# A change to a kernel

A Trainium2 kernel in Tile for eight cores. Each change is traced through the code before it is run; then its result is given, and at the end why.

## The inputs

From the reference program:

~~~python
kernel_name = 'mk_seq_preln_d1_jaxref_r8_88239e'
~~~

The reference program's inputs, by name, type and shape, before any split over the cores:

~~~text
L0_attn_x: bfloat16 [4, 1024, 128]
L0_attn_Wq: bfloat16 [128, 128]
L0_attn_bq: bfloat16 [128]
L0_attn_Wk: bfloat16 [128, 128]
L0_attn_bk: bfloat16 [128]
L0_attn_Wv: bfloat16 [128, 128]
L0_attn_bv: bfloat16 [128]
L0_attn_Wo: bfloat16 [128, 128]
L0_attn_bo: bfloat16 [128]
L0_ffn_ew: bfloat16 [6, 3]
L0_ffn_act_w: bfloat16 [6]
L0_ffn_We: bfloat16 [20, 128, 128]
L0_ffn_be: bfloat16 [20, 128]
L0_ffn_Wq: bfloat16 [6, 128, 128]
L0_ffn_Wk: bfloat16 [6, 128, 128]
L0_ffn_Wv: bfloat16 [6, 128, 128]
L0_ffn_Wo: bfloat16 [6, 128, 128]
L0_ffn_ln_g: bfloat16 [128]
L0_ffn_ln_b: bfloat16 [128]
~~~

## The kernel

This version passes the check below.

~~~python
from contextlib import ExitStack
import concourse.bass as bass
from concourse import mybir
from concourse.masks import make_identity
F32 = mybir.dt.float32
BF = mybir.dt.bfloat16
AF = mybir.ActivationFunctionType
ALU = mybir.AluOpType
AX = mybir.AxisListType
N_NODE = 6
EQ, EK, EV, IK, IV = [], [], [], [], []
_l = 0
for _c in range(N_NODE):
    _n = min(_c + 1, 5)
    EQ.append(_l + _n - 1)
    EK.append(_l)
    EV.append(_l + _n // 2)
    IK.append(_c - _n)
    IV.append(_c - _n + _n // 2)
    _l += _n
R_BQ, R_BV, R_BO, R_G, R_B = 20, 21, 22, 23, 24
NVEC = 25
def input_shard_spec():
    return {"L0_attn_x": (("core_a", "core_b"), None, None)}
def kernel(tc, ins, outs):
    nc = tc.nc
    out = outs[0]
    x = ins["L0_attn_x"]
    pid = nc.partition_id()
    half = pid % 2
    partner = (pid // 2) * 2 + (1 - half)
    with ExitStack() as es:
        const = es.enter_context(tc.sbuf_pool(name="const", bufs=1))
        wk = es.enter_context(tc.sbuf_pool(name="wk", bufs=2))
        ptp = es.enter_context(tc.sbuf_pool(name="ptp", bufs=6))
        psS = es.enter_context(tc.psum_pool(name="psS", bufs=2))
        psT = es.enter_context(tc.psum_pool(name="psT", bufs=2))
        psA = es.enter_context(tc.psum_pool(name="psA", bufs=1))
        psM = es.enter_context(tc.psum_pool(name="psM", bufs=1))
        rx = {}
        for key in ("x", 0, 1, 2, "f"):
            for h in range(2):
                rx[key, h] = const.tile([128, 8, 256], BF, name=f"rx{key}_{h}")
        keys = list(rx)
        cc = es.enter_context(
            tc.collective(
                replica_groups=[list(range(8))],
                shared_outs=[rx[k][:] for k in keys],
                sems=len(keys),
            )
        )
        sem = dict(zip(keys, cc.sems))
        xo = const.tile([128, 4, 128], BF, name="xo")
        xt = const.tile([128, 4, 128], BF, name="xt")
        for tile_, hf in ((xo, half), (xt, 1 - half)):
            nc.sync.dma_start(
                out=tile_[:], in_=x[0, bass.ds(hf * 512, 512), :].rearrange("(t p) d -> p t d", p=128)
            )
        w0 = const.tile([128, 4, 128], BF, name="w0")
        for i, n in enumerate(("Wq", "Wk", "Wv", "Wo")):
            nc.scalar.dma_start(out=w0[:, i, :], in_=ins["L0_attn_" + n][:, :])
        vec = const.tile([NVEC, 128], BF, name="vec")
        nc.sync.dma_start(out=vec[0:20, :], in_=ins["L0_ffn_be"][:, :])
        for r, n in (
            (R_BQ, "L0_attn_bq"),
            (R_BV, "L0_attn_bv"),
            (R_BO, "L0_attn_bo"),
            (R_G, "L0_ffn_ln_g"),
            (R_B, "L0_ffn_ln_b"),
        ):
            nc.sync.dma_start(out=vec[r : r + 1, :], in_=ins[n][:].unsqueeze(0))
        sc = const.tile([1, 24], BF, name="sc")
        nc.sync.dma_start(out=sc[:, 0:18], in_=ins["L0_ffn_ew"][:, :].flatten().unsqueeze(0))
        nc.sync.dma_start(out=sc[:, 18:24], in_=ins["L0_ffn_act_w"][:].unsqueeze(0))
        We = const.tile([128, 20, 128], BF, name="We")
        nc.sync.dma_start(out=We[:], in_=ins["L0_ffn_We"][:, :, :].rearrange("e i o -> i e o"))
        WF = {}
        for n in ("Wq", "Wk", "Wv", "Wo"):
            WF[n] = const.tile([128, 6, 128], BF, name="F" + n)
            nc.sync.dma_start(out=WF[n][:], in_=ins["L0_ffn_" + n][:, :, :].rearrange("c i o -> i c o"))
        es.enter_context(
            tc.manual_schedule(
                engines={
                    mybir.EngineType.PE,
                    mybir.EngineType.Activation,
                    mybir.EngineType.DVE,
                    mybir.EngineType.Pool,
                }
            )
        )
        def evac(o, i, bias=None, eng="a"):
            if eng == "v":
                if bias is None:
                    nc.vector.tensor_copy(o, i)
                else:
                    nc.vector.tensor_scalar(o, i, bias, None, op0=ALU.add)
            elif bias is None:
                nc.scalar.activation(o, i, AF.Copy)
            else:
                nc.scalar.activation(o, i, AF.Identity, bias=bias)
        ident = const.tile([128, 128], BF, name="ident")
        make_identity(nc, ident[:])
        mhalf = const.tile([128, 8], F32, name="mhalf")
        nc.gpsimd.memset(mhalf[:], -0.5)
        ones = const.tile([1, 128], BF, name="ones")
        nc.vector.memset(ones[:], 1.0)
        idv = ident[:].rearrange("p (j r) -> p j r", j=4)
        kone, mx = {}, {}
        WQ0 = const.tile([128, 16, 32], BF, name="WQ0")
        WK0 = const.tile([128, 16, 32], BF, name="WK0")
        IQ0 = const.tile([128, 16, 32], BF, name="IQ0")
        WVO0 = const.tile([128, 2, 128], BF, name="WVO0")
        nc.gpsimd.memset(WK0[:], 0.0)
        nc.gpsimd.memset(WQ0[:], 0.0)
        nc.gpsimd.memset(IQ0[:], 0.0)
        nc.gpsimd.tensor_copy(IQ0[:, :, 0:8], ident[:].rearrange("p (h d) -> p h d", d=8))
        def norm_stats(src_list, eps, n):
            mv = wk.tile([128, n, 2], F32, name="mv", tag=f"mv{n}")
            for i, s in enumerate(src_list):
                st = wk.tile([128, 6], F32, name="st", tag="st", bufs=4)
                nc.vector.bn_stats(st[:], s)
                nc.vector.bn_aggr(mv[:, i, :], st[:])
            ve = wk.tile([128, n], F32, name="ve", tag=f"ve{n}")
            nc.gpsimd.tensor_scalar(ve[:], mv[:, :, 1], eps, None, op0=ALU.add)
            rs = wk.tile([128, n], F32, name="rs", tag=f"rs{n}")
            nc.gpsimd.tensor_tensor(rs[:], ve[:], mhalf[:, 0:n], op=ALU.pow)
            return mv, rs
        def pmt(shape, dt=F32):
            return psM.tile(shape, dt, name="pm")
        pt = pmt([128, 512], BF)
        for i in range(4):
            nc.tensor.transpose(pt[:, i * 128 : (i + 1) * 128], w0[:, i, :], ident[:])
        evac(WK0[:, :, 0:8], pt[:, 128:256].rearrange("p (h d) -> p h d", d=8))
        evac(WQ0[:, :, 0:8], pt[:, 0:128].rearrange("p (h d) -> p h d", d=8))
        evac(WVO0[:], pt[:, 256:512].rearrange("p (a d) -> p a d", a=2))
        WQ0f = WQ0[:].rearrange("p h r -> p (h r)")
        WK0f = WK0[:].rearrange("p h r -> p (h r)")
        IQ0f = IQ0[:].rearrange("p h r -> p (h r)")
        hT = [const.tile([128, 512], BF, name=f"hT{s}") for s in range(2)]
        sts = [norm_stats([src[:, t, :] for t in range(4)], 1e-5, 4) for src in (xo, xt)]
        kone[8] = const.tile([128, 1], F32, name="kone8")
        nc.vector.tensor_reduce(out=kone[8][:], in_=idv[:, :, 8:10], axis=AX.XY, op=ALU.add)
        for s, src in ((0, xo), (1, xt)):
            mv, rs = sts[s]
            hb = wk.tile([128, 4, 128], BF, name="hb")
            pt = psS.tile([128, 512], BF, name="S")
            for t in range(4):
                nc.vector.tensor_scalar(
                    hb[:, t, :], src[:, t, :], mv[:, t, 0:1], rs[:, t : t + 1], op0=ALU.subtract, op1=ALU.mult
                )
                nc.tensor.transpose(pt[:, t * 128 : (t + 1) * 128], hb[:, t, :], ident[:])
            evac(hT[s][:], pt[:])
        vT = const.tile([128, NVEC], BF, name="vT")
        bQ0 = const.tile([128, 4], F32, name="bQ0")
        scb = const.tile([128, 24], F32, name="scb")
        bcs = const.tile([128, 3, 128], F32, name="bcs")
        xb = const.tile([128, 4, 128], F32, name="xb")
        pv = psA.tile([128, NVEC + 1], BF, name="acc")
        nc.tensor.transpose(pv[:, 0:NVEC], vec[:], ident[0:NVEC, 0:NVEC])
        evac(vT[:], pv[:, 0:NVEC], eng="v")
        pb = psA.tile([128, 32], F32, name="acc")
        for g in range(4):
            nc.tensor.matmul(
                pb[:, g : g + 1], IQ0f[:, g * 128 : (g + 1) * 128], vT[:, R_BQ : R_BQ + 1], start=True, stop=True
            )
        nc.tensor.matmul(pb[:, 4:28], ones[:], sc[:], start=True, stop=True)
        evac(bQ0[:], pb[:, 0:4], eng="v")
        evac(scb[:], pb[:, 4:28], eng="v")
        events = []
        def at(t, fn, *a, **k):
            events.append((t, len(events), fn, a, k))
        def run_events():
            for t, _, fn, a, k in sorted(events, key=lambda e: e[:2]):
                fn(*a, **k)
            events.clear()
        def make_k(KT, g, s, WK, src, dk, eng="a"):
            pk = pmt([128, 512])
            nc.tensor.matmul(pk[:], WK[:, g * 128 : (g + 1) * 128], src, start=True, stop=True)
            evac(KT[:, g, s * 512 : (s + 1) * 512], pk[:], bias=kone[dk][:], eng=eng)
        def make_v(V, s, H, dk, WV, src, eng="a"):
            pk = pmt([128, 4, H, dk])
            for t in range(4):
                nc.tensor.matmul(
                    pk[:, t, :, :].rearrange("p h d -> p (h d)"), src[:, t * 128 : (t + 1) * 128], WV, start=True, stop=True
                )
            evac(V[:, 4 * s : 4 * s + 4, :, 0:dk], pk[:], eng=eng)
        class Unit:
            def __init__(self, dk, G, scale, WQ, bQ, src, KT, V):
                self.dk, self.G, self.scale, self.WQ, self.bQ, self.src = dk, G, scale, WQ, bQ, src
                self.KT, self.V = KT, V
                self.QT, self.QM, self.m2, self.nm = {}, {}, {}, {}
                self.PT, self.acc = {}, {}
                self.ctx = None
            def q(self, gs, eng="a"):
                pq = pmt([128, len(gs), 256])
                for i, g in enumerate(gs):
                    nc.tensor.matmul(pq[:, i, :], self.WQ[:, g * 128 : (g + 1) * 128], self.src(), start=True, stop=True)
                for i, g in enumerate(gs):
                    self.QT[g] = wk.tile([128, 256], BF, name="QT", tag="QT", bufs=6)
                    evac(self.QT[g][:], pq[:, i, :], bias=self.bQ[:, g : g + 1], eng=eng)
            def s_step(self, g, qt, j, kh):
                dk = self.dk
                if g not in self.m2:
                    self.m2[g] = wk.tile([128, 2, 4, 2], F32, name="m2", tag="m2", bufs=3)
                S = psS.tile([128, 512], F32, name="S")
                nc.tensor.matmul(
                    S[:],
                    self.QT[g][32 * j : 32 * j + dk, qt * 128 : (qt + 1) * 128],
                    self.KT[32 * j : 32 * j + dk, g, kh * 512 : (kh + 1) * 512],
                    start=True,
                    stop=True,
                    tile_position=(32 * j, 0),
                )
                nc.vector.reduce_max(self.m2[g][:, qt, j, kh : kh + 1], S[:], axis=AX.X)
            def fin_max(self, g):
                dk = self.dk
                nm = wk.tile([128, 2, 4], F32, name="nm")
                nc.vector.tensor_reduce(out=nm[:], in_=self.m2[g][:], axis=AX.X, op=ALU.max, negate=True)
                M = mx[dk, g % 2]
                nc.vector.tensor_copy(M[:, :, :, dk], nm[:])
                nc.vector.tensor_tensor(out=M[:, :, :, dk + 1], in0=nm[:], in1=M[:, :, :, dk], op=ALU.subtract)
            def qm(self, g):
                M = mx[self.dk, g % 2]
                pq = pmt([128, 256])
                src = self.src()
                for qt in range(2):
                    qs = slice(qt * 128, (qt + 1) * 128)
                    nc.tensor.matmul(pq[:, qs], self.WQ[:, g * 128 : (g + 1) * 128], src[:, qs], start=True, stop=False)
                    nc.tensor.matmul(
                        pq[:, qs], M[:, qt, :, :].rearrange("p j r -> p (j r)"), ident[:], start=False, stop=True
                    )
                self.QM[g] = wk.tile([128, 256], BF, name="QM")
                evac(self.QM[g][:], pq[:], bias=self.bQ[:, g : g + 1])
            def e_step(self, g, k):
                dk = self.dk
                pr, kq = divmod(k, 4)
                if kq == 0:
                    self.PT[g, pr] = ptp.tile([128, 2, 8, 256], BF, name="PT")
                ST = psT.tile([128, 2, 512], F32, name="ST")
                for kk in range(2):
                    for jj in range(2):
                        j = 2 * pr + jj
                        kt = 2 * kq + kk
                        nc.tensor.matmul(
                            ST[:, jj, kk * 256 : (kk + 1) * 256],
                            self.KT[32 * j : 32 * j + dk + 2, g, kt * 128 : (kt + 1) * 128],
                            self.QM[g][32 * j : 32 * j + dk + 2, :],
                            start=True,
                            stop=True,
                            tile_position=(32 * j, 0),
                        )
                nc.scalar.activation(
                    self.PT[g, pr][:, :, 2 * kq : 2 * kq + 2, :],
                    ST[:].rearrange("p j (k q) -> p j k q", k=2),
                    AF.Exp,
                    scale=self.scale,
                )
            def pv(self, g, pr):
                acc = psA.tile([128, 2, 2, self.dk + 1], F32, name="acc")
                self.acc[g, pr] = acc
                h0 = 4 * g + 2 * pr
                PT = self.PT[g, pr]
                for qt in range(2):
                    for jj in range(2):
                        for kt in range(8):
                            nc.tensor.matmul(
                                acc[:, qt, jj, :],
                                PT[:, jj, kt, qt * 128 : (qt + 1) * 128],
                                self.V[:, kt, h0 + jj, :],
                                start=(kt == 0),
                                stop=(kt == 7),
                            )
            def norm(self, g, pr):
                dk = self.dk
                acc = self.acc[g, pr]
                if self.ctx is None:
                    self.ctx = wk.tile([128, 2, 4 * self.G, dk], BF, name="ctx", tag="ctx")
                h0 = 4 * g + 2 * pr
                rc = wk.tile([128, 2, 2, 1], F32, name="rc")
                nc.vector.reciprocal(rc[:], acc[:, :, :, dk : dk + 1])
                nc.vector.tensor_tensor(
                    out=self.ctx[:, :, h0 : h0 + 2, :],
                    in0=acc[:, :, :, 0:dk],
                    in1=rc[:].to_broadcast([128, 2, 2, dk]),
                    op=ALU.mult,
                )
            def cT_(self):
                pc = pmt([128, 256], BF)
                for qt in range(2):
                    nc.tensor.transpose(
                        pc[:, qt * 128 : (qt + 1) * 128],
                        self.ctx[:, qt, :, :].rearrange("p h d -> p (h d)"),
                        ident[:],
                    )
                self.cT = wk.tile([128, 256], BF, name="cT")
                evac(self.cT[:], pc[:])
            def plan(self, T0, tails, pv_shift=lambda g, pr: 0, khmajor=False):
                for g in range(self.G):
                    t0 = T0 + 16 * g
                    order = [(qt, j, kh) for qt in range(2) for j in range(4) for kh in range(2)]
                    if khmajor:
                        order.sort(key=lambda o: o[2])
                    for i, o in enumerate(order):
                        at(t0 + i, self.s_step, g, *o)
                    at(t0 + 15.2, self.fin_max, g)
                    at(t0 + 17.5, self.qm, g)
                    for k in range(8):
                        at(t0 + 19 + 2 * k, self.e_step, g, k)
                    for pr in range(2):
                        t = t0 + 29 + 6 * pr + pv_shift(g, pr)
                        at(t, self.pv, g, pr)
                        at(t + 2.2, self.norm, g, pr)
                last = T0 + 16 * (self.G - 1)
                at(last + 38.5, self.cT_)
                tails(last)
        KT0 = const.tile([128, 4, 1024], BF, name="KT0")
        V0 = const.tile([128, 8, 16, 9], BF, name="V0")
        x1 = const.tile([128, 4, 128], F32, name="x1")
        x1b = const.tile([128, 4, 128], F32, name="x1b")
        nT = {}
        for c in range(-1, 5):
            w = 2 if c <= 2 else 1
            nT[c] = [const.tile([128, w, 256], BF, name=f"n{c+1}_{h}") for h in range(2)]
        def nsrc(c, h):
            return nT[c][h][:].rearrange("p a q -> p (a q)")
        def send(key, h, src):
            cc.remote_dma_broadcast_einops(rx[key, h][:], src, remote_sem=sem[key, h], repeat="R p f -> S p R f")
        def receive(key, h, dst):
            cc.wait_inc(sem[key, h], 16, acquire=[rx[key, h][:]])
            nc.gpsimd.tensor_copy(dst, rx[key, h][:, bass.ds(partner, 1), :].rearrange("p r f -> p (r f)"))
        def bias_rows():
            pbo = pmt([128, 3, 128])
            nc.tensor.matmul(
                pbo[:, 0, :], vT[:, R_BV : R_BV + 1].to_broadcast([128, 128]), WVO0[:, 1, :], start=True, stop=False
            )
            for i, r in enumerate((R_BO, R_G, R_B)):
                nc.tensor.matmul(
                    pbo[:, i, :],
                    ident[0:NVEC, r : r + 1].to_broadcast([NVEC, 128]),
                    vec[:],
                    start=(i > 0),
                    stop=True,
                )
            evac(bcs[:], pbo[:])
            nc.gpsimd.tensor_tensor(xb[:], bcs[:, 0:1, :].to_broadcast([128, 4, 128]), xo[:], op=ALU.add)
        def setup_pool():
            for i in range(2):
                mx[8, i] = const.tile([128, 2, 4, 32], BF, name=f"mx8_{i}")
                nc.gpsimd.memset(mx[8, i][:], 0.0)
            nc.gpsimd.memset(V0[:, :, :, 8:9], 1.0)
            for i in range(2):
                mx[16, i] = const.tile([128, 2, 4, 32], BF, name=f"mx16_{i}")
                nc.gpsimd.memset(mx[16, i][:], 0.0)
        setup_pool()
        kone[16] = const.tile([128, 1], F32, name="kone16")
        def kone16():
            nc.vector.tensor_reduce(out=kone[16][:], in_=idv[:, :, 16:18], axis=AX.XY, op=ALU.add)
        at(20.3, kone16)
        U0 = [
            Unit(8, 4, 8 ** -0.5, WQ0f, bQ0, (lambda h=h: hT[0][:, h * 256 : (h + 1) * 256]), KT0, V0) for h in range(2)
        ]
        at(-10, make_k, KT0, 0, 0, WK0f, hT[0][:], 8)
        at(-9, U0[0].q, [0, 1], eng="v")
        at(-8, make_k, KT0, 0, 1, WK0f, hT[1][:], 8)
        at(2.5, make_k, KT0, 1, 0, WK0f, hT[0][:], 8)
        at(4.5, make_k, KT0, 1, 1, WK0f, hT[1][:], 8)
        at(6.5, make_v, V0, 0, 16, 8, WVO0[:, 0, :], hT[0])
        at(8.5, make_v, V0, 1, 16, 8, WVO0[:, 0, :], hT[1])
        at(10.5, U0[0].q, [2, 3])
        at(12.5, make_k, KT0, 2, 0, WK0f, hT[0][:], 8)
        at(14.5, make_k, KT0, 2, 1, WK0f, hT[1][:], 8)
        at(22.5, bias_rows)
        at(25.5, make_k, KT0, 3, 0, WK0f, hT[0][:], 8)
        at(28.5, make_k, KT0, 3, 1, WK0f, hT[1][:], 8)
        at(54.5, U0[1].q, [0, 1])
        at(57.5, U0[1].q, [2, 3])
        def l0_out(h):
            po = pmt([128, 2, 128])
            for qt in range(2):
                nc.tensor.matmul(po[:, qt, :], U0[h].cT[:, qt * 128 : (qt + 1) * 128], WVO0[:, 1, :], start=True, stop=True)
            xs = x1[:, 2 * h : 2 * h + 2, :]
            nc.vector.tensor_tensor(out=xs, in0=po[:], in1=xb[:, 2 * h : 2 * h + 2, :], op=ALU.add)
            U0[h].st = norm_stats([x1[:, 2 * h + t, :] for t in range(2)], 1e-5, 2)
        def l0_nb(h):
            mv, rs = U0[h].st
            U0[h].nb = wk.tile([128, 2, 128], BF, name="nb")
            for t in range(2):
                nc.vector.tensor_scalar(
                    U0[h].nb[:, t, :], x1[:, 2 * h + t, :], mv[:, t, 0:1], rs[:, t : t + 1], op0=ALU.subtract, op1=ALU.mult
                )
        def l0_send(h):
            pc = pmt([128, 256], BF)
            for t in range(2):
                nc.tensor.transpose(pc[:, t * 128 : (t + 1) * 128], U0[h].nb[:, t, :], ident[:])
            evac(nT[-1][h][:, 0, :], pc[:])
            send("x", h, nT[-1][h][:, 0, :])
        for h in range(2):
            def tails(last, h=h):
                at(last + 40.6, l0_out, h)
                at(last + 43.5, l0_nb, h)
                at(last + 45, l0_send, h)
                at(last + 45 + (8 if h == 0 else 0.1), receive, "x", h, nT[-1][h][:, 1, :])
            U0[h].plan(64 * h, tails)
        W = [dict() for _ in range(N_NODE)]
        def prep_pool(c):
            w = W[c]
            w["WeS"] = const.tile([128, 3, 128], BF, name=f"WeS{c}")
            for i, e in enumerate((EQ[c], EK[c], EV[c])):
                nc.gpsimd.tensor_scalar(
                    w["WeS"][:, i, :], We[:, e, :], scb[:, 3 * c + i : 3 * c + i + 1], None, op0=ALU.mult
                )
            w["Wo"] = const.tile([128, 128], BF, name=f"WoS{c}")
            nc.gpsimd.tensor_scalar(w["Wo"][:], WF["Wo"][:, c, :], scb[:, 18 + c : 19 + c], None, op0=ALU.mult)
            w["sl"] = wk.tile([128, 2, 8, 32], BF, name="sl")
            nc.gpsimd.memset(w["sl"][:], 0.0)
            for i, n in enumerate(("Wq", "Wk")):
                nc.gpsimd.tensor_copy(w["sl"][:, i, :, 0:16], WF[n][:, c, :].rearrange("p (h d) -> p h d", d=16))
            w["bes"] = wk.tile([128, 2], BF, name="bes")
            for i, (e, k) in enumerate(((EQ[c], 3 * c), (EV[c], 3 * c + 2))):
                nc.gpsimd.tensor_scalar(w["bes"][:, i : i + 1], vT[:, e : e + 1], scb[:, k : k + 1], None, op0=ALU.mult)
        def prep1(c):
            w = W[c]
            pw = pmt([128, 3, 128], BF)
            for i in range(3):
                nc.tensor.transpose(pw[:, i, :], w["WeS"][:, i, :], ident[:])
            w["WeT"] = wk.tile([128, 3, 128], BF, name="WeT")
            evac(w["WeT"][:], pw[:])
        def prep2(c):
            w = W[c]
            pw = pmt([128, 2, 256])
            for i in range(2):
                nc.tensor.matmul(
                    pw[:, i, :], w["WeT"][:, i, :], w["sl"][:, i, :, :].rearrange("p h r -> p (h r)"), start=True, stop=True
                )
            w["QK"] = const.tile([128, 2, 256], BF, name=f"WQK{c}")
            evac(w["QK"][:], pw[:])
        def prep3(c):
            w = W[c]
            pw = pmt([128, 132])
            nc.tensor.matmul(pw[:, 0:128], w["WeT"][:, 2, :], WF["Wv"][:, c, :], start=True, stop=True)
            for g in range(2):
                nc.tensor.matmul(
                    pw[:, 128 + g : 129 + g],
                    w["sl"][:, 0, 4 * g : 4 * g + 4, :].rearrange("p h r -> p (h r)"),
                    w["bes"][:, 0:1],
                    start=True,
                    stop=True,
                )
            nc.tensor.matmul(pw[:, 130:131], WF["Wv"][:, c, :], w["bes"][:, 1:2], start=True, stop=True)
            w["V"] = const.tile([128, 128], BF, name=f"WV{c}")
            evac(w["V"][:], pw[:, 0:128])
            w["bQ"] = const.tile([128, 2], F32, name=f"bQn{c}")
            evac(w["bQ"][:], pw[:, 128:130])
            w["tv"] = wk.tile([128, 1], BF, name="tv")
            evac(w["tv"][:], pw[:, 130:131])
        def prep4(c):
            w = W[c]
            pw = pmt([128, 1])
            nc.tensor.matmul(pw[:], w["Wo"][:], w["tv"][:], start=True, stop=True)
            w["bN"] = const.tile([128, 1], F32, name=f"bN{c}")
            nc.vector.tensor_tensor(out=w["bN"][:], in0=pw[:], in1=w["bes"][:, 0:1], op=ALU.add)
        b5r = const.tile([1, 128], BF, name="b5r")
        def prep5():
            b5 = const.tile([128, 2], BF, name="b5")
            nc.vector.tensor_copy(b5[:, 0:1], W[5]["bN"][:])
            p5 = pmt([1, 128], BF)
            nc.tensor.transpose(p5[:], b5[:, 0:1], ident[:])
            evac(b5r[:], p5[:], eng="v")
        slots = [
            16 * n + o
            for n in range(2, 8)
            for o in ((4, 6, 8, 10, 12, 14) if n not in (3, 5) else ((4, 12, 14) if n == 3 else (14,)))
        ]
        for c in range(N_NODE):
            base = slots[4 * c : 4 * c + 4]
            at(base[0] - 14, prep_pool, c)
            for t, f in zip(base, (prep1, prep2, prep3, prep4)):
                at(t, f, c)
        at(slots[24], prep5)
        at(124, lambda: nc.gpsimd.tensor_tensor(x1b[:, 0:2, :], x1[:, 0:2, :], bcs[:, 2:3, :].to_broadcast([128, 2, 128]), op=ALU.add))
        KTs = [const.tile([128, 2, 1024], BF, name=f"KT_{i}") for i in range(2)]
        Vs = []
        for i in range(2):
            v = const.tile([128, 8, 8, 17], BF, name=f"V_{i}")
            Vs.append(v)
        def vones():
            for v in Vs:
                nc.gpsimd.memset(v[:, :, :, 16:17], 1.0)
        at(40, vones)
        fin = const.tile([128, 4, 128], BF, name="fin")
        def nk(c, g, s):
            make_k(KTs[c % 2], g, s, W[c]["QK"][:, 1, :], nsrc(IK[c], s), 16)
        def nv(c, s):
            make_v(Vs[c % 2], s, 8, 16, W[c]["V"][:], nsrc(IV[c], s))
        class Lazy:
            def __init__(self, f):
                self.f = f
            def __getitem__(self, k):
                return self.f()[k]
        UN = {}
        for c in range(N_NODE):
            for h in range(2):
                UN[c, h] = Unit(
                    16,
                    2,
                    0.25,
                    Lazy(lambda c=c: W[c]["QK"][:, 0, :]),
                    Lazy(lambda c=c: W[c]["bQ"]),
                    (lambda c=c, h=h: nT[c - 1][h][:, 0, :]),
                    KTs[c % 2],
                    Vs[c % 2],
                )
        def node_out(c, h):
            po = pmt([128, 256])
            nc.tensor.matmul(po[:], W[c]["WeS"][:, 0, :], nT[c - 1][h][:, 0, :], start=True, stop=False)
            nc.tensor.matmul(po[:], W[c]["Wo"][:], UN[c, h].cT[:], start=False, stop=True)
            d = nT[c][h][:, 0, :]
            evac(d, po[:], bias=W[c]["bN"][:])
            if c <= 2:
                send(c, h, d)
        def final_out(h):
            c = 5
            q = nT[4][h][:, 0, :]
            po = pmt([128, 2, 128])
            for t in range(2):
                ts_ = slice(t * 128, (t + 1) * 128)
                nc.tensor.matmul(po[:, t, :], q[:, ts_], W[c]["WeS"][:, 0, :], start=True, stop=False)
                nc.tensor.matmul(po[:, t, :], UN[c, h].cT[:, ts_], W[c]["Wo"][:], start=False, stop=False)
                nc.tensor.matmul(po[:, t, :], ones[:], b5r[:], start=False, stop=True)
            UN[c, h].po = po
            UN[c, h].st = norm_stats([po[:, t, :] for t in range(2)], 1e-6, 2)
        def final_send(h):
            po = UN[5, h].po
            mv, rs = UN[5, h].st
            tmp = wk.tile([128, 2, 128], F32, name="tmp")
            for t in range(2):
                nc.vector.tensor_scalar(
                    tmp[:, t, :], po[:, t, :], mv[:, t, 0:1], rs[:, t : t + 1], op0=ALU.subtract, op1=ALU.mult
                )
            nc.vector.tensor_tensor(
                out=tmp[:], in0=tmp[:], in1=bcs[:, 1:2, :].to_broadcast([128, 2, 128]), op=ALU.mult
            )
            f = fin[:, 2 * h : 2 * h + 2, :]
            nc.vector.tensor_tensor(out=f, in0=tmp[:], in1=x1b[:, 2 * h : 2 * h + 2, :], op=ALU.add)
            send("f", h, f.rearrange("p t d -> p (t d)"))
        def final_store(h):
            cc.wait_inc(sem["f", h], 16, acquire=[rx["f", h][:]])
            for r in range(8):
                base = (r % 2) * 512 + h * 256
                nc.sync.dma_start(
                    out=out[r // 2, base : base + 256, :].rearrange("(t p) d -> p t d", p=128),
                    in_=rx["f", h][:, r, :].rearrange("p (t d) -> p t d", t=2),
                )
        B0 = 160
        at(140, nk, 0, 0, 0)
        at(142, nk, 0, 1, 0)
        at(144, nv, 0, 0)
        at(146, UN[0, 0].q, [0, 1])
        at(B0 + 7.5, nk, 0, 0, 1)
        at(B0 + 9.5, nk, 0, 1, 1)
        at(B0 + 11.5, nv, 0, 1)
        at(B0 + 13.5, UN[0, 1].q, [0, 1])
        at(B0 + 14, lambda: nc.gpsimd.tensor_tensor(x1b[:, 2:4, :], x1[:, 2:4, :], bcs[:, 2:3, :].to_broadcast([128, 2, 128]), op=ALU.add))
        for c in range(N_NODE):
            Tc = B0 + 64 * c
            for h in range(2):
                def tails(last, c=c, h=h):
                    if c < 5:
                        at(last + 40.6, node_out, c, h)
                        at(last + 42.6, UN[c + 1, h].q, [0, 1])
                        if c <= 2:
                            at(last + 50, receive, c, h, nT[c][h][:, 1, :])
                    else:
                        at(last + 40.6, final_out, h)
                        at(last + 43.5, final_send, h)
                        at(last + 52, final_store, h)
                shift = (lambda g, pr: (11.5, 8, 1.5, 0)[2 * g + pr]) if (c, h) == (1, 0) else (lambda g, pr: 0)
                UN[c, h].plan(Tc + 32 * h, tails, shift, khmajor=(c == 0 and h == 0))
            if c + 1 < N_NODE:
                for i, (g, s) in enumerate(((0, 0), (0, 1), (1, 0), (1, 1))):
                    off = (36, 38, 40, 42)[i] if c != 1 else (40.5, 46.7, 51.5, 60.5)[i]
                    at(Tc + off, nk, c + 1, g, s)
                for s in range(2):
                    if c == 0:
                        off = (100, 102.3)[s]
                    elif c == 1:
                        off = (62.5, 67.5)[s]
                    else:
                        off = (44, 46)[s]
                    at(Tc + off, nv, c + 1, s)
        run_events()
~~~

## The check

Each version is built for the chip and then run in the instruction-level simulator with its race detector on. The run must end, and the outputs must be finite and agree with the reference within bounds. A version can fail by a data race, a semaphore race, a deadlock, NaN or inf, wrong values, a read of memory that it has not written, or a refusal by the build. The simulator fills memory that was never written with NaN and refuses most reads of bytes that still belong to an earlier tile. Tile gives a tile its slot at its first write; tiles of one tag take their slots in the order in which the code first writes them, while other ready work may be reordered; a deadlock over slots is found when the kernel is built.

## Change 1, to the kernel above

~~~diff
--- before.py
+++ after.py
@@ -33,8 +33,7 @@
         const = es.enter_context(tc.sbuf_pool(name="const", bufs=1))
         wk = es.enter_context(tc.sbuf_pool(name="wk", bufs=2))
         ptp = es.enter_context(tc.sbuf_pool(name="ptp", bufs=6))
-        psS = es.enter_context(tc.psum_pool(name="psS", bufs=2))
-        psT = es.enter_context(tc.psum_pool(name="psT", bufs=2))
+        psB = es.enter_context(tc.psum_pool(name="psB", bufs=3))
         psA = es.enter_context(tc.psum_pool(name="psA", bufs=1))
         psM = es.enter_context(tc.psum_pool(name="psM", bufs=1))
         rx = {}
@@ -143,7 +142,7 @@
         for s, src in ((0, xo), (1, xt)):
             mv, rs = sts[s]
             hb = wk.tile([128, 4, 128], BF, name="hb")
-            pt = psS.tile([128, 512], BF, name="S")
+            pt = psB.tile([128, 512], BF, name="B")
             for t in range(4):
                 nc.vector.tensor_scalar(
                     hb[:, t, :], src[:, t, :], mv[:, t, 0:1], rs[:, t : t + 1], op0=ALU.subtract, op1=ALU.mult
@@ -198,24 +197,28 @@
                 for i, g in enumerate(gs):
                     self.QT[g] = wk.tile([128, 256], BF, name="QT", tag="QT", bufs=6)
                     evac(self.QT[g][:], pq[:, i, :], bias=self.bQ[:, g : g + 1], eng=eng)
-            def s_step(self, g, qt, j, kh):
+            def s_step(self, g, qt, pr, kh):
                 dk = self.dk
                 if g not in self.m2:
-                    self.m2[g] = wk.tile([128, 2, 4, 2], F32, name="m2", tag="m2", bufs=3)
-                S = psS.tile([128, 512], F32, name="S")
-                nc.tensor.matmul(
-                    S[:],
-                    self.QT[g][32 * j : 32 * j + dk, qt * 128 : (qt + 1) * 128],
-                    self.KT[32 * j : 32 * j + dk, g, kh * 512 : (kh + 1) * 512],
-                    start=True,
-                    stop=True,
-                    tile_position=(32 * j, 0),
-                )
-                nc.vector.reduce_max(self.m2[g][:, qt, j, kh : kh + 1], S[:], axis=AX.X)
+                    self.m2[g] = wk.tile([128, 2, 2, 2, 2], F32, name="m2", tag="m2", bufs=3)
+                S = psB.tile([128, 2, 512], F32, name="B")
+                for jj in range(2):
+                    j = 2 * pr + jj
+                    nc.tensor.matmul(
+                        S[:, jj, :],
+                        self.QT[g][32 * j : 32 * j + dk, qt * 128 : (qt + 1) * 128],
+                        self.KT[32 * j : 32 * j + dk, g, kh * 512 : (kh + 1) * 512],
+                        start=True,
+                        stop=True,
+                        tile_position=(32 * j, 0),
+                    )
+                nc.vector.reduce_max(self.m2[g][:, kh, qt, pr, :], S[:], axis=AX.X)
             def fin_max(self, g):
                 dk = self.dk
                 nm = wk.tile([128, 2, 4], F32, name="nm")
-                nc.vector.tensor_reduce(out=nm[:], in_=self.m2[g][:], axis=AX.X, op=ALU.max, negate=True)
+                nc.vector.tensor_reduce(
+                    out=nm[:], in_=self.m2[g][:].rearrange("p k q a b -> p q (a b) k"), axis=AX.X, op=ALU.max, negate=True
+                )
                 M = mx[dk, g % 2]
                 nc.vector.tensor_copy(M[:, :, :, dk], nm[:])
                 nc.vector.tensor_tensor(out=M[:, :, :, dk + 1], in0=nm[:], in1=M[:, :, :, dk], op=ALU.subtract)
@@ -236,7 +239,7 @@
                 pr, kq = divmod(k, 4)
                 if kq == 0:
                     self.PT[g, pr] = ptp.tile([128, 2, 8, 256], BF, name="PT")
-                ST = psT.tile([128, 2, 512], F32, name="ST")
+                ST = psB.tile([128, 2, 512], F32, name="B")
                 for kk in range(2):
                     for jj in range(2):
                         j = 2 * pr + jj
@@ -255,21 +258,21 @@
                     AF.Exp,
                     scale=self.scale,
                 )
-            def pv(self, g, pr):
-                acc = psA.tile([128, 2, 2, self.dk + 1], F32, name="acc")
-                self.acc[g, pr] = acc
+            def pv(self, g, pr, qt):
+                if qt == 0:
+                    self.acc[g, pr] = psA.tile([128, 2, 2, self.dk + 1], F32, name="acc")
+                acc = self.acc[g, pr]
                 h0 = 4 * g + 2 * pr
                 PT = self.PT[g, pr]
-                for qt in range(2):
-                    for jj in range(2):
-                        for kt in range(8):
-                            nc.tensor.matmul(
-                                acc[:, qt, jj, :],
-                                PT[:, jj, kt, qt * 128 : (qt + 1) * 128],
-                                self.V[:, kt, h0 + jj, :],
-                                start=(kt == 0),
-                                stop=(kt == 7),
-                            )
+                for jj in range(2):
+                    for kt in range(8):
+                        nc.tensor.matmul(
+                            acc[:, qt, jj, :],
+                            PT[:, jj, kt, qt * 128 : (qt + 1) * 128],
+                            self.V[:, kt, h0 + jj, :],
+                            start=(kt == 0),
+                            stop=(kt == 7),
+                        )
             def norm(self, g, pr):
                 dk = self.dk
                 acc = self.acc[g, pr]
@@ -294,24 +297,29 @@
                     )
                 self.cT = wk.tile([128, 256], BF, name="cT")
                 evac(self.cT[:], pc[:])
-            def plan(self, T0, tails, pv_shift=lambda g, pr: 0, khmajor=False):
+            def plan(self, T0, tails, pv_shift=lambda g, pr: 0, early=None):
                 for g in range(self.G):
-                    t0 = T0 + 16 * g
-                    order = [(qt, j, kh) for qt in range(2) for j in range(4) for kh in range(2)]
-                    if khmajor:
-                        order.sort(key=lambda o: o[2])
-                    for i, o in enumerate(order):
-                        at(t0 + i, self.s_step, g, *o)
-                    at(t0 + 15.2, self.fin_max, g)
-                    at(t0 + 17.5, self.qm, g)
+                    t0 = T0 + 8 * g
+                    i = 0
+                    for kh in range(2):
+                        for qt in range(2):
+                            for pr in range(2):
+                                t = t0 + i
+                                if early is not None and kh == 0:
+                                    t = early[4 * g + i]
+                                at(t, self.s_step, g, qt, pr, kh)
+                                i += 1
+                    at(t0 + 7.2, self.fin_max, g)
+                    at(t0 + 8.8, self.qm, g)
                     for k in range(8):
-                        at(t0 + 19 + 2 * k, self.e_step, g, k)
+                        at(t0 + 9.5 + k, self.e_step, g, k)
                     for pr in range(2):
-                        t = t0 + 29 + 6 * pr + pv_shift(g, pr)
-                        at(t, self.pv, g, pr)
-                        at(t + 2.2, self.norm, g, pr)
-                last = T0 + 16 * (self.G - 1)
-                at(last + 38.5, self.cT_)
+                        t = t0 + 13.9 + 3.7 * pr + pv_shift(g, pr)
+                        at(t, self.pv, g, pr, 0)
+                        at(t + (1 if pr == 0 else 0.2), self.pv, g, pr, 1)
+                        at(t + (2.2 if pr == 0 else 1.5), self.norm, g, pr)
+                last = T0 + 8 * (self.G - 1)
+                at(last + 19.6 + pv_shift(self.G - 1, 1), self.cT_)
                 tails(last)
         KT0 = const.tile([128, 4, 1024], BF, name="KT0")
         V0 = const.tile([128, 8, 16, 9], BF, name="V0")
@@ -355,25 +363,25 @@
         kone[16] = const.tile([128, 1], F32, name="kone16")
         def kone16():
             nc.vector.tensor_reduce(out=kone[16][:], in_=idv[:, :, 16:18], axis=AX.XY, op=ALU.add)
-        at(20.3, kone16)
+        at(10.3, kone16)
         U0 = [
             Unit(8, 4, 8 ** -0.5, WQ0f, bQ0, (lambda h=h: hT[0][:, h * 256 : (h + 1) * 256]), KT0, V0) for h in range(2)
         ]
         at(-10, make_k, KT0, 0, 0, WK0f, hT[0][:], 8)
         at(-9, U0[0].q, [0, 1], eng="v")
         at(-8, make_k, KT0, 0, 1, WK0f, hT[1][:], 8)
-        at(2.5, make_k, KT0, 1, 0, WK0f, hT[0][:], 8)
-        at(4.5, make_k, KT0, 1, 1, WK0f, hT[1][:], 8)
-        at(6.5, make_v, V0, 0, 16, 8, WVO0[:, 0, :], hT[0])
-        at(8.5, make_v, V0, 1, 16, 8, WVO0[:, 0, :], hT[1])
-        at(10.5, U0[0].q, [2, 3])
-        at(12.5, make_k, KT0, 2, 0, WK0f, hT[0][:], 8)
-        at(14.5, make_k, KT0, 2, 1, WK0f, hT[1][:], 8)
-        at(22.5, bias_rows)
-        at(25.5, make_k, KT0, 3, 0, WK0f, hT[0][:], 8)
-        at(28.5, make_k, KT0, 3, 1, WK0f, hT[1][:], 8)
-        at(54.5, U0[1].q, [0, 1])
-        at(57.5, U0[1].q, [2, 3])
+        at(1.9, make_k, KT0, 1, 0, WK0f, hT[0][:], 8)
+        at(2.9, make_k, KT0, 1, 1, WK0f, hT[1][:], 8)
+        at(3.9, make_v, V0, 0, 16, 8, WVO0[:, 0, :], hT[0])
+        at(4.9, make_v, V0, 1, 16, 8, WVO0[:, 0, :], hT[1])
+        at(5.9, U0[0].q, [2, 3])
+        at(6.9, make_k, KT0, 2, 0, WK0f, hT[0][:], 8)
+        at(9.9, make_k, KT0, 2, 1, WK0f, hT[1][:], 8)
+        at(10.9, bias_rows)
+        at(11.9, make_k, KT0, 3, 0, WK0f, hT[0][:], 8)
+        at(12.9, make_k, KT0, 3, 1, WK0f, hT[1][:], 8)
+        at(27.5, U0[1].q, [0, 1])
+        at(28.7, U0[1].q, [2, 3])
         def l0_out(h):
             po = pmt([128, 2, 128])
             for qt in range(2):
@@ -396,11 +404,11 @@
             send("x", h, nT[-1][h][:, 0, :])
         for h in range(2):
             def tails(last, h=h):
-                at(last + 40.6, l0_out, h)
-                at(last + 43.5, l0_nb, h)
-                at(last + 45, l0_send, h)
-                at(last + 45 + (8 if h == 0 else 0.1), receive, "x", h, nT[-1][h][:, 1, :])
-            U0[h].plan(64 * h, tails)
+                at(last + 20.7, l0_out, h)
+                at(last + 22, l0_nb, h)
+                at(last + 22.6, l0_send, h)
+                at(last + 22.6 + (5 if h == 0 else 0.1), receive, "x", h, nT[-1][h][:, 1, :])
+            U0[h].plan(32 * h, tails)
         W = [dict() for _ in range(N_NODE)]
         def prep_pool(c):
             w = W[c]
@@ -466,18 +474,26 @@
             p5 = pmt([1, 128], BF)
             nc.tensor.transpose(p5[:], b5[:, 0:1], ident[:])
             evac(b5r[:], p5[:], eng="v")
-        slots = [
-            16 * n + o
-            for n in range(2, 8)
-            for o in ((4, 6, 8, 10, 12, 14) if n not in (3, 5) else ((4, 12, 14) if n == 3 else (14,)))
-        ]
+        slots = [13.9, 14.9]
+        for w in range(2, 7):
+            slots += [
+                8 * w + o
+                for o in {3: (1.9, 2.6, 5.3, 6.1, 6.9), 5: (1.9, 2.7, 7.3)}.get(w, (1.9, 2.9, 3.9, 4.9, 5.9, 6.9))
+            ]
         for c in range(N_NODE):
             base = slots[4 * c : 4 * c + 4]
-            at(base[0] - 14, prep_pool, c)
+            at(base[0] - 7, prep_pool, c)
             for t, f in zip(base, (prep1, prep2, prep3, prep4)):
                 at(t, f, c)
         at(slots[24], prep5)
-        at(124, lambda: nc.gpsimd.tensor_tensor(x1b[:, 0:2, :], x1[:, 0:2, :], bcs[:, 2:3, :].to_broadcast([128, 2, 128]), op=ALU.add))
+        def x1_bias(h):
+            nc.gpsimd.tensor_tensor(
+                x1b[:, 2 * h : 2 * h + 2, :],
+                x1[:, 2 * h : 2 * h + 2, :],
+                bcs[:, 2:3, :].to_broadcast([128, 2, 128]),
+                op=ALU.add,
+            )
+        at(62, x1_bias, 0)
         KTs = [const.tile([128, 2, 1024], BF, name=f"KT_{i}") for i in range(2)]
         Vs = []
         for i in range(2):
@@ -486,10 +502,10 @@
         def vones():
             for v in Vs:
                 nc.gpsimd.memset(v[:, :, :, 16:17], 1.0)
-        at(40, vones)
+        at(20, vones)
         fin = const.tile([128, 4, 128], BF, name="fin")
-        def nk(c, g, s):
-            make_k(KTs[c % 2], g, s, W[c]["QK"][:, 1, :], nsrc(IK[c], s), 16)
+        def nk(c, g, s, eng="a"):
+            make_k(KTs[c % 2], g, s, W[c]["QK"][:, 1, :], nsrc(IK[c], s), 16, eng)
         def nv(c, s):
             make_v(Vs[c % 2], s, 8, 16, W[c]["V"][:], nsrc(IV[c], s))
         class Lazy:
@@ -551,41 +567,42 @@
                     out=out[r // 2, base : base + 256, :].rearrange("(t p) d -> p t d", p=128),
                     in_=rx["f", h][:, r, :].rearrange("p (t d) -> p t d", t=2),
                 )
-        B0 = 160
-        at(140, nk, 0, 0, 0)
-        at(142, nk, 0, 1, 0)
-        at(144, nv, 0, 0)
-        at(146, UN[0, 0].q, [0, 1])
-        at(B0 + 7.5, nk, 0, 0, 1)
-        at(B0 + 9.5, nk, 0, 1, 1)
-        at(B0 + 11.5, nv, 0, 1)
-        at(B0 + 13.5, UN[0, 1].q, [0, 1])
-        at(B0 + 14, lambda: nc.gpsimd.tensor_tensor(x1b[:, 2:4, :], x1[:, 2:4, :], bcs[:, 2:3, :].to_broadcast([128, 2, 128]), op=ALU.add))
+        B0 = 80
+        at(65.9, nk, 0, 0, 0)
+        at(66.9, nk, 0, 1, 0)
+        at(67.9, UN[0, 0].q, [0, 1])
+        at(70.9, nv, 0, 0)
+        at(B0 - 0.9, nk, 0, 0, 1)
+        at(B0 - 0.8, nk, 0, 1, 1, eng="v")
+        at(B0 + 10, nv, 0, 1)
+        at(B0 + 12, UN[0, 1].q, [0, 1])
+        at(B0 + 14, x1_bias, 1)
         for c in range(N_NODE):
-            Tc = B0 + 64 * c
+            Tc = B0 + 32 * c
             for h in range(2):
                 def tails(last, c=c, h=h):
                     if c < 5:
-                        at(last + 40.6, node_out, c, h)
-                        at(last + 42.6, UN[c + 1, h].q, [0, 1])
+                        at(last + 20.7, node_out, c, h)
+                        at(last + 21.8, UN[c + 1, h].q, [0, 1])
                         if c <= 2:
-                            at(last + 50, receive, c, h, nT[c][h][:, 1, :])
+                            at(last + 25, receive, c, h, nT[c][h][:, 1, :])
                     else:
-                        at(last + 40.6, final_out, h)
-                        at(last + 43.5, final_send, h)
-                        at(last + 52, final_store, h)
-                shift = (lambda g, pr: (11.5, 8, 1.5, 0)[2 * g + pr]) if (c, h) == (1, 0) else (lambda g, pr: 0)
-                UN[c, h].plan(Tc + 32 * h, tails, shift, khmajor=(c == 0 and h == 0))
+                        at(last + 20.7, final_out, h)
+                        at(last + 22, final_send, h)
+                        at(last + 26, final_store, h)
+                shift = (lambda g, pr: (6.3, 4.9, 2.2, 0.8)[2 * g + pr]) if (c, h) == (1, 0) else (lambda g, pr: 0)
+                early = [69.2, 70.2, 71.2, 72.2, 73.2, 74.2, 75, 75.3] if (c, h) == (0, 0) else None
+                UN[c, h].plan(Tc + 16 * h, tails, shift, early)
             if c + 1 < N_NODE:
                 for i, (g, s) in enumerate(((0, 0), (0, 1), (1, 0), (1, 1))):
-                    off = (36, 38, 40, 42)[i] if c != 1 else (40.5, 46.7, 51.5, 60.5)[i]
+                    off = (18.2, 19.4, 20.6, 21.8)[i] if c != 1 else (20.6, 21.8, 22.9, 25.9)[i]
                     at(Tc + off, nk, c + 1, g, s)
                 for s in range(2):
                     if c == 0:
-                        off = (100, 102.3)[s]
+                        off = (50.2, 51.4)[s]
                     elif c == 1:
-                        off = (62.5, 67.5)[s]
+                        off = (26.9, 30.9)[s]
                     else:
-                        off = (44, 46)[s]
+                        off = (22.9, 25.9)[s]
                     at(Tc + off, nv, c + 1, s)
         run_events()
~~~

### Trace

1. Hunks in order.
 - Pools: `psS` and `psT` become one `psB`, three buffers, tag `B`.
 - The hT transposes write a `B` tile.
 - `s_step` does two heads into a two-bank `S`; `m2` becomes [128, kh, qt, pr, jj]; `fin_max` reduces a rearranged view.
 - `e_step` takes its `ST` from `B`.
 - `pv` is split by `qt`, with `acc` made at `qt == 0`.
 - `plan` runs at 8 units per group and gains `early`.
 - All event times, the prep `slots`, `x1_bias` and the `nk` eng argument are rewritten.

2. PSUM space. A `B` tile [128, 2, 512] F32 is 4096 bytes, two banks. Three make 6, plus `psA` 1 and `psM` 1: 8 of 8. The bf16 `pt` is smaller and shares the tag. It fits exactly.

3. `s_step`. For pr=0, j is 0 and 1, at row tiles 0 and 32; for pr=1, 64 and 96. Could two row tiles write one bank at once? `S[:, jj, :]` is 2048 bytes, so jj=0 and jj=1 lie in different banks, as in `ST[:, jj, ...]`. The next user of the slot waits for the reader of the old tile. Each matmul writes 512 columns, one bank.

4. `reduce_max(self.m2[g][:, kh, qt, pr, :], S[:], axis=AX.X)` reduces [128,2,512] to [128,2]; one PSUM input on VectorE and an F32 SBUF output are legal. The loops over kh, qt and pr fill all 16 entries before `fin_max`. The view "p q (a b) k" has strides 4, 1, 8; a and b merge cleanly and (a b) equals j = 2*pr + jj. `nm` keeps [128,2,4], so the values match.

5. Does the shared `B` tag form a slot cycle? In each event the matmuls and the one reader (DVE for `S`, ACT for `ST`) are issued together. No `B` tile is held across events, so its release never depends on later `B` work.

6. `acc` has one buffer. Ordinary group: pv at t0+13.9 and 14.9, norm 16.1; pr=1 at 17.6 and 17.8, norm 19.1; the next group starts at t0+21.9. Shifted unit (1,0), T0=112: 132.2, 133.2, norm 134.4; 134.5, 134.7, norm 136.0; 136.1, 137.1, norm 138.3; 138.4, 138.6, norm 139.9. `cT_` is at 140.4 and `node_out` at 140.7. The unit before ends its norm at 123.1 and the one after begins at 141.9. No two `acc` tiles overlap. Splitting `qt` is safe with `start`: the Trainium skill's PSUM page states that it clears bits and not data, and each group is finished before the next opens.

7. `psM` has one buffer, and `final_out` holds `po` until `final_send`. For h=0 that is 268.7 to 270; for h=1, 284.7 to 286. Other `pmt` users nearby are `cT_` at 267.6 and 283.6 and `qm` at 264.8 and 272.8. None falls inside, so no slot cycle. Every other `pmt` event is self-contained.

8. Layer 0 readiness. `make_k` for group 1 is at 1.9 and 2.9, s from 8; group 2 at 6.9 and 9.9, s from 16; group 3 at 11.9 and 12.9, s from 24. V at 3.9 and 4.9, first `pv` at 13.9. `q` for [2,3] at 5.9, for U0[1] at 27.5 and 28.7, used from 32. QT with six slots: U0[1] takes 4, 5, 0, 1, and slots 0 and 1 were last read by 15. UN[0,0] at 67.9 takes 2 and 3, last read by 31.

9. Early scores of UN[0,0]. `early[4 * g + i]` has i in 0..3 while kh is 0, giving indices 0..7 of eight. They run at 69.2 to 75.3, after `nk` g0 at 65.9, g1 at 66.9 and q at 67.9. Their source, half 0, is received at 51.6. Half 1 is sent at 78.6, received at 78.7, `nk` at 79.1 and 79.2, and read by kh=1 from 84. `m2` holds two live tiles of three. The `eng="v"` path adds a [128,1] F32 scalar, a form that `q` already uses.

10. Prep slots. The list is 2+6+5+6+3+6 = 28; `slots[24]` is 51.9, after prep4(5) at 50.9. `bes` has two buffers: prep_pool(4) at 29.9 precedes prep4(2) at 30.1, which still reads `bes` 2, and prep_pool(5) at 35.7 precedes prep4(3) at 35.9. Is that a deadlock? Pool waits at its first `bes` write. prep4(2) needs `Wo` 2, made by Pool at 18.9, and `tv` 2, made by ACT at 29.3, then PE and DVE. None of this, nor the PE and DVE work just ahead of it, needs a Pool instruction behind the stalled write. The release comes and Pool goes on; likewise for 35.7. `sl` is freed by prep3 at 29.3 and 34.9, before 29.9 and 35.7. For prep_pool(2) near 18.9 beside prep4(0), either order resolves by the same argument.

11. Node readiness. IK is -1 for nodes 0..4 and 0 for node 5; IV is -1, 0, 0, 1, 1, 2. Node 1: V at 130.2 and 131.4, after receives at 113 and 129, before pv at 132.2. Node 2: V at 138.9 and 142.9 over `Vs[0]`, last read at 121.8. Node 3: 166.9 and 169.9, after receives at 145 and 161; `Vs[1]` was last read at 153.8. Node 5 reads nT[2], received by 193, at 230.9.

12. KT reuse: node 2 writes `KTs[0]` from 132.6 to 137.9; the last old e_step is at 120.5 and the first new s at 144. Node 3 writes from 162.2; the old reader ends at 152.5. The gap recurs for later nodes.

13. PT has six slots. For unit (1,0) they are taken at 121.5, 125.5, 129.5, 133.5, then 137.5 and 141.5 for the next unit; the first is freed after 133.2. The count never forces a wait on later PE work. QM is taken at t0+8.8 and last read at t0+16.5, with two slots. `mx` is rewritten two groups later.

14. Collectives: every send precedes its receive on each core and each key keeps its own semaphore and increment of 16. `x1_bias` at 62 and 94 follows x1 at 44.7 and 76.7.

15. No fault was found. The riskiest access is the early `bes` write in prep_pool(4) and (5); it closes because prep4 needs only earlier Pool results. Next is the shared `B` ring, closed by the reader in the same event. The forecast is a pass.

Verdict before the run: it passes the check (chance of passing: 88 in 100).

### Result

The version passed the check.

## Why change 1 passed

A near version deadlocked:

~~~text
concourse.bass_interp.DeadlockException: Deadlock detected!
Tile acc_2991 (needed by I-2992, InstMatmult from kernel.py::269) is waiting for a slot of tag 'acc' (without tag= or offset=, a tile's tag is its name) of pool 'psA' (bufs=1); all of that tag's slots are held by acc_2945.
If the tiles on a line above must be live at the same time, raise bufs= for their tag or give some of them another tag.
Core 0, ins I-2993, InstMatmult from kernel.py::269 deadlocked waiting for instruction I-2992, InstMatmult from kernel.py::269 to start in instruction I-2993
[cut]
~~~

From that version to this one:

~~~diff
--- before.py
+++ after.py
@@ -320,5 +320,5 @@
                         at(t + (2.2 if pr == 0 else 1.5), self.norm, g, pr)
                 last = T0 + 8 * (self.G - 1)
-                at(last + 19.6, self.cT_)
+                at(last + 19.6 + pv_shift(self.G - 1, 1), self.cT_)
                 tails(last)
         KT0 = const.tile([128, 4, 1024], BF, name="KT0")
@@ -591,5 +591,5 @@
                         at(last + 22, final_send, h)
                         at(last + 26, final_store, h)
-                shift = (lambda g, pr: (6.3, 3.8, 0.7, 0)[2 * g + pr]) if (c, h) == (1, 0) else (lambda g, pr: 0)
+                shift = (lambda g, pr: (6.3, 4.9, 2.2, 0.8)[2 * g + pr]) if (c, h) == (1, 0) else (lambda g, pr: 0)
                 early = [69.2, 70.2, 71.2, 72.2, 73.2, 74.2, 75, 75.3] if (c, h) == (0, 0) else None
                 UN[c, h].plan(Tc + 16 * h, tails, shift, early)
~~~

The place that could most easily have broken is `psA`, whose `acc` has one slot, in unit (1,0), where the values are delayed.

With `(6.3, 4.9, 2.2, 0.8)` and T0=112, group 0 runs `pv` pr=0 at 132.2 and 133.2 and its `norm` at 134.4. The pr=1 `pv` first writes `acc` at 134.5, after that reader. Group 1 follows at 136.1, after the norm at 136.0, then at 138.4, after 138.3.

The near version's 3.8 put that pr=1 `pv` at 133.4, ahead of the norm at 134.4. PE would stand on the slot. The `s_step` of unit (1,1) at 134 puts its matmuls on PE behind that stall, and its `reduce_max` on DVE ahead of the norm. So PE waits for DVE and DVE waits for PE. The message shows the `acc` slot wait, `acc_2991` against the holder `acc_2945`; it does not name events, but the 46 numbers between the two fit the pr=0 tile, its 32 `pv` matmuls and the `e_step` (6), `make_k` (3) and `s_step` (4) issued between 132.2 and 133.4, so these are the pr=1 and pr=0 tiles of group 0.

The `cT_` shift belongs to the same edit: the last norm moves from 139.1 to 139.9, so `cT_` moves from 139.6 to 140.4. The deciding rule comes from the code's event order together with the message's one-slot wait.

On a chip. No chip run of this version is shown, and a pass in the simulator leaves that open.

The trace in hindsight. The forecast was right. Step 6 decided it, with the four `acc` spans of unit (1,0) and the `cT_` time; all its figures recount. Step 1 overstates one point: the events at -10, -9 and -8 keep their times, so not all event times are rewritten. 

Step 6 did not say why an early `pv` would be fatal: the `s_step` at 134 sits between stall and norm. Step 10 applied that test to `bes` (29.9 before 30.1, 35.7 before 35.9), where no such work intervenes; the pass settles that doubt, and the tie at 18.9 falls with prep4(0) first, by event count. Step 15 ranked `bes` and the `B` ring first and left out the `acc` margins of 0.1.

To carry over. When event times of a manually ordered kernel are compressed, check for each single-slot PSUM tag that the old tile's reader is issued before the next first write. If it is not, look for work between them that makes the reader's engine wait on the stalled engine.
